# A change to a kernel

A Trainium2 kernel in raw Bass. Each change is traced through the code before it is run; then its result is given, and at the end why.

## The kernel

This version passes the check below. Parts that the changes do not touch are left out, as marked.

~~~python
import numpy as np
import concourse.bass as bass
from concourse import mybir
from contextlib import ExitStack
B, S, E = 4, 512, 128
H, D = 16, 64
T = 128
NT = S // T
PAIRS = H // 2
UNITS = PAIRS * B
HALF = [slice(0, D), slice(D, 2 * D)]
def self_attention(nc, banks, attn_t, xT, w_qkv, b_qk, causal, ident_f, later, later_in):
    f32, f32r, bf16 = mybir.dt.float32, mybir.dt.float32r, mybir.dt.bfloat16
    ALU, ACT, AX = mybir.AluOpType, mybir.ActivationFunctionType, mybir.AxisListType
    ctx = ExitStack()
    with ctx:
        sb = lambda name, shape, dt=f32: ctx.enter_context(nc.sbuf_tensor(name, shape, dt))
        sem = lambda name: ctx.enter_context(nc.semaphore(name))
        x_t = sb("x_t", [128, B * S])
        x_hi = sb("x_hi", [128, B * S], f32r)
        x_lo = sb("x_lo", [128, B * S], f32r)
        w_all = sb("w_all", [128, PAIRS, 3, 2 * D])
        w_hi = sb("w_hi", [128, PAIRS, 2, 2 * D], f32r)
        w_lo = sb("w_lo", [128, PAIRS, 2, 2 * D], f32r)
        bias_qk = sb("bias_qk", [128, 2, PAIRS])
        neg_mask = sb("neg_mask", [128, S])
        unused = sb("unused", [128, 2, NT, S], bf16)
        ident_r = sb("ident_r", [128, 128])
        ones64 = sb("ones64", [128, D])
        ones_r = sb("ones_r", [128, 128], f32r)
        q_hi, q_lo, k_hi, k_lo = (sb(n, [128, 2, S], f32r) for n in ("q_hi", "q_lo", "k_hi", "k_lo"))
        v_nat = sb("v_nat", [128, 4, NT, 2 * D])
        neg_max = sb("neg_max", [128, 2, NT, 128])
        shift = sb("shift", [128, 2, S], f32r)
        probs = sb("probs", [128, 2, 2560])
        p_sum = sb("p_sum", [128, 2, 2, S - T])
        ln_sum = sb("ln_sum", [128, S])
        r_near = sb("r_near", [128, S])
        r_neg = sb("r_neg", [128, S])
        st = banks[:, 0:2, :]
        mx = banks[:, 2:4, :]
        aux = [banks[:, 4, :], banks[:, 5, :]]
        o_ps = banks[:, 6, :]
        su = banks[:, 7, :]
        x_in = [sem(f"x_in{b}") for b in range(B)]
        w_in, w_rest_in, const_in = sem("w_in"), sem("w_rest_in"), sem("const_in")
        x_hi_out, x_lo_out, w_hi_out, w_lo_out, filled = (
            sem("x_hi_out"), sem("x_lo_out"), sem("w_hi_out"), sem("w_lo_out"), sem("filled"))
        q_done, k_done, v_done, rows_done = sem("q_done"), sem("k_done"), sem("v_done"), sem("rows_done")
        max_done, st_done, o_done, sum_done = sem("max_done"), sem("st_done"), sem("o_done"), sem("sum_done")
        qh_out, kh_out, v_out, rows_out, exp_out = (
            sem("qh_out"), sem("kh_out"), sem("v_out"), sem("rows_out"), sem("exp_out"))
        ln_out, near_out = sem("ln_out"), sem("near_out")
        ql_out, kl_out, max_out, err_out, neg_out, o_out = (
            sem("ql_out"), sem("kl_out"), sem("max_out"), sem("err_out"), sem("neg_out"), sem("o_out"))
        masked, added, summed = sem("masked"), sem("added"), sem("summed")
        CONSTS = 16 * 3
        AT, STEP = (0, 1024, 1792, 1792 + 256), (512, 384, 384, 384)
        GROUPS = (((0, 0),), ((1, 0),), ((2, 0), (3, 256)))
        FILLS = (((3, 0),), ((2, 0),), ((1, 0), (0, 256)))
        def has(v):
            return 0 <= v < UNITS
        def place(v):
            return v // PAIRS, v % PAIRS
        def p_of(v, j, h, lo, hi):
            at = AT[j] + h * STEP[j]
            return probs[:, v % 2, at + lo:at + hi]
        block = ctx.enter_context(nc.Block())
        @block.tensor
        def _(pe):
            mm = nc.tensor.matmul
            def maxima(v, k):
                if k == 0:
                    pe.wait_ge(qh_out, v + 1)
                    pe.wait_ge(kh_out, v + 1)
                if v or k:
                    pe.wait_ge(max_out, 3 * v + k)
                for i, at in FILLS[k]:
                    n = (i + 1) * T
                    for h in (0, 1):
                        last = mm(mx[:, h, at:at + n], q_hi[HALF[h], v % 2, i * T:(i + 1) * T], k_hi[HALF[h], v % 2, 0:n],
                                  start=True, stop=True)
                last.then_inc(max_done, 1)
            def scores(v, g):
                par = v % 2
                if g == 0:
                    pe.wait_ge(ql_out, v + 1)
                    pe.wait_ge(kl_out, v + 1)
                if v or g:
                    pe.wait_ge(exp_out, 3 * v + g)
                for j, at in GROUPS[g]:
                    ks, n = slice(j * T, (j + 1) * T), S - j * T
                    for c, (k, q) in enumerate(((k_hi, q_hi), (k_hi, q_lo), (k_lo, q_hi))):
                        for h in (0, 1):
                            mm(st[:, h, at:at + n], k[HALF[h], par, ks], q[HALF[h], par, j * T:S],
                               start=(c == 0), stop=False)
                    if g == 0:
                        pe.wait_ge(rows_out, v + 1)
                    for h in (0, 1):
                        last = mm(st[:, h, at:at + n], ones_r[HALF[h], :], shift[HALF[h], par, j * T:S],
                                  start=False, stop=True)
                last.then_inc(st_done, 1)
            def rows(v):
                pe.wait_ge(max_out, 3 * v + 3)
                if v >= 2:
                    pe.wait_ge(neg_out, v - 1)
                for i in range(NT):
                    last = nc.tensor.transpose(su[:, i * T:(i + 1) * T], neg_max[:, v % 2, i, :], ident_r[:, :])
                last.then_inc(rows_done, 1)
            def sums(v):
                pe.wait_ge(summed, v + 1)
                if v + 1 >= UNITS:
                    pe.wait_ge(neg_out, v)
                for h in (0, 1):
                    mm(su[HALF[h], 0:T], ones64[:, :], p_of(v, 0, h, 0, T), start=True, stop=True)
                for h in (0, 1):
                    last = mm(su[HALF[h], T:S], ones64[:, :], p_sum[:, v % 2, h, :], start=True, stop=True)
                last.then_inc(sum_done, 1)
            def weigh(v, blocks):
                if blocks[0] == 0:
                    pe.wait_ge(masked, 3 * v + 3)
                    pe.wait_ge(v_out, v + 1)
                    if v:
                        pe.wait_ge(o_out, v)
                for j in blocks:
                    for h in (0, 1):
                        last = mm(o_ps[HALF[h], j * T:S], v_nat[:, v % 4, j, HALF[h]], p_of(v, j, h, 0, S - j * T),
                                  start=(j == 0), stop=(j == NT - 1))
                if blocks[-1] == NT - 1:
                    last.then_inc(o_done, 1)
            def values(v):
                b, p = place(v)
                if v:
                    pe.wait_ge(kl_out, v)
                elif v == 0:
                    pe.wait_ge(x_in[0], 16)
                if p == 0 and b:
                    pe.wait_ge(x_in[b], 16)
                for i in range(NT):
                    last = mm(aux[1][:, i * T:(i + 1) * T], x_t[:, b * S + i * T:b * S + (i + 1) * T],
                              w_all[:, p, 2, :], start=True, stop=True)
                last.then_inc(v_done, 1)
            def project(v):
                b, p = place(v)
                xs = slice(b * S, (b + 1) * S)
                if b == 0:
                    pe.wait_ge(w_lo_out, p + 1)
                if p == 0:
                    pe.wait_ge(x_lo_out, b + 1)
                if v:
                    pe.wait_ge(ql_out, v)
                for w, done in ((0, q_done), (1, k_done)):
                    if w == 1:
                        pe.wait_ge(v_out, v + 1)
                    mm(aux[w], w_hi[:, p, w, :], x_hi[:, xs], start=True, stop=False)
                    mm(aux[w], w_hi[:, p, w, :], x_lo[:, xs], start=False, stop=False)
                    mm(aux[w], w_lo[:, p, w, :], x_hi[:, xs], start=False, stop=True).then_inc(done, 1)
            def slot(u):
                if has(u):
                    scores(u, 0)
                if has(u + 1):
                    maxima(u + 1, 0)
                if has(u - 1):
                    sums(u - 1)
                if has(u):
                    scores(u, 1)
                if has(u - 1):
                    weigh(u - 1, (0,))
                if has(u + 1):
                    maxima(u + 1, 1)
                if has(u):
                    scores(u, 2)
                if has(u - 1):
                    weigh(u - 1, (1,))
                if has(u + 2):
                    values(u + 2)
                if has(u + 1):
                    maxima(u + 1, 2)
                if has(u - 1):
                    weigh(u - 1, (2, 3))
                if has(u + 2):
                    project(u + 2)
                if has(u + 1):
                    rows(u + 1)
            pe.wait_ge(w_in, 16)
            pe.wait_ge(const_in, CONSTS)
            pe.wait_ge(filled, 1)
            for u in range(-2, UNITS + 1):
                if u == -1:
                    pe.wait_ge(w_rest_in, 16)
                slot(u)
        @block.scalar
        def _(act):
            act.preload_act_table_set("natural_log_exp_and_others")
            def split_x(b):
                act.wait_ge(x_in[b], 16)
                nc.scalar.copy(x_hi[:, b * S:(b + 1) * S], x_t[:, b * S:(b + 1) * S]).then_inc(x_hi_out, 1)
            def exponentials(v, g):
                act.wait_ge(st_done, 3 * v + g + 1)
                j, n = GROUPS[g][0][0], STEP[g]
                nc.scalar.activation(probs[:, v % 2, AT[j]:AT[j] + 2 * n].rearrange("p (h s) -> p h s", h=2),
                                     st[:, :, 0:n], ACT.Exp, scale=D ** -0.5).then_inc(exp_out, 1)
            def slot(u):
                if has(u):
                    act.wait_ge(rows_done, u + 1)
                    nc.scalar.copy(shift[:, u % 2, :], su).then_inc(rows_out, 1)
                    exponentials(u, 0)
                if has(u - 1):
                    act.wait_ge(sum_done, u)
                    nc.scalar.activation(ln_sum[:, :], su, ACT.Ln).then_inc(ln_out, 1)
                if has(u):
                    exponentials(u, 1)
                if has(u - 1):
                    act.wait_ge(ln_out, u)
                    if u >= 2:
                        act.wait_ge(neg_out, u - 1)
                    nc.scalar.activation(r_near[:, :], ln_sum[:, :], ACT.Exp, scale=-1.0).then_inc(near_out, 1)
                if has(u):
                    exponentials(u, 2)
                if has(u + 2):
                    v = u + 2
                    p = place(v)[1]
                    act.wait_ge(v_done, v + 1)
                    nc.scalar.copy(v_nat[:, v % 4, :, :].rearrange("p i d -> p (i d)"), aux[1]).then_inc(v_out, 1)
                    for w, (done, dst, out) in enumerate(((q_done, q_hi, qh_out), (k_done, k_hi, kh_out))):
                        act.wait_ge(done, v + 1)
                        nc.scalar.activation(dst[:, v % 2, :], aux[w], ACT.Identity,
                                             bias=bias_qk[:, w, p:p + 1]).then_inc(out, 1)
            split_x(0)
            act.wait_ge(const_in, CONSTS)
            for u in range(-2, UNITS + 1):
                slot(u)
                if u % PAIRS == 2 and u // PAIRS + 1 < B:
                    split_x(u // PAIRS + 1)
        @block.vector
        def _(dve):
            V = nc.vector
            def split_x(b):
                dve.wait_ge(x_hi_out, b + 1)
                xs = slice(b * S, (b + 1) * S)
                V.tensor_tensor(x_lo[:, xs], x_t[:, xs], x_hi[:, xs].bitcast(f32), ALU.subtract).then_inc(x_lo_out, 1)
            def maxima(v, k):
                if k == 0 and v >= 2:
                    dve.wait_ge(rows_done, v - 1)
                dve.wait_ge(max_done, 3 * v + k + 1)
                for i, at in FILLS[k]:
                    n = (i + 1) * T
                    for h in (0, 1):
                        last = V.tensor_tensor_reduce(
                            out=unused[:, h, i, 0:n], in0=mx[:, h, at:at + n], in1=neg_mask[:, S - n:S], scale=-1.0,
                            scalar=3.0e38, op0=ALU.add, op1=ALU.min, accum_out=neg_max[:, v % 2, i, h * D:h * D + 1])
                last.then_inc(max_out, 1)
            def low_halves(v):
                p = place(v)[1]
                for w, ready, hi, lo, out in ((0, qh_out, q_hi, q_lo, ql_out), (1, kh_out, k_hi, k_lo, kl_out)):
                    dve.wait_ge(ready, v + 1)
                    V.scalar_tensor_tensor(
                        out=lo[:, v % 2, :], in0=aux[w], scalar=bias_qk[:, w, p:p + 1],
                        in1=hi[:, v % 2, :].bitcast(f32), op0=ALU.add, op1=ALU.subtract).then_inc(out, 1)
            def slot(u):
                if has(u + 1):
                    low_halves(u + 1)
                    maxima(u + 1, 0)
                    maxima(u + 1, 1)
                if has(u - 1):
                    dve.wait_ge(near_out, u)
                    V.tensor_tensor(su, su, r_near[:, :], ALU.mult).then_inc(err_out, 1)
                if has(u + 1):
                    maxima(u + 1, 2)
                if has(u - 1):
                    b, p = place(u - 1)
                    dve.wait_ge(err_out, u)
                    if u >= 2:
                        dve.wait_ge(o_out, u - 1)
                    V.scalar_tensor_tensor(out=r_neg[:, :], in0=su, scalar=2.0, in1=r_near[:, :],
                                           op0=ALU.subtract, op1=ALU.mult).then_inc(neg_out, 1)
                    dve.wait_ge(neg_out, u)
                    dve.wait_ge(o_done, u)
                    V.scalar_tensor_tensor(out=attn_t[:, p, b * S:(b + 1) * S], in0=o_ps, scalar=-1.0,
                                           in1=r_neg[:, :], op0=ALU.mult, op1=ALU.mult).then_inc(o_out, 1)
            split_x(0)
            dve.wait_ge(const_in, CONSTS)
            dve.wait_ge(filled, 1)
            for u in range(-1, UNITS + 1):
                slot(u)
                if u % PAIRS == 2 and u // PAIRS + 1 < B:
                    split_x(u // PAIRS + 1)
        @block.gpsimd
        def _(pool):
            def split_w(p):
                if p == 0:
                    pool.wait_ge(w_in, 16)
                elif p == 1:
                    pool.wait_ge(w_rest_in, 16)
                qk = w_all[:, p, 0:2, :]
                nc.gpsimd.tensor_copy(w_hi[:, p, :, :], qk).then_inc(w_hi_out, 1)
                pool.wait_ge(w_hi_out, p + 1)
                nc.gpsimd.tensor_tensor(w_lo[:, p, :, :], qk, w_hi[:, p, :, :].bitcast(f32),
                                        ALU.subtract).then_inc(w_lo_out, 1)
            def causal(blk, pattern):
                return nc.gpsimd.affine_select(out=blk, in_=blk, compare_op=ALU.is_ge, fill=0.0, base=0,
                                               pattern=pattern + [[1, T]], channel_multiplier=-1)
            def slot(u):
                if u + 3 < PAIRS:
                    split_w(u + 3)
                if not has(u):
                    return
                p, acc = probs[:, u % 2, :], p_sum[:, u % 2, :, :]
                heads = lambda j, lo, hi: p[:, AT[j]:AT[j] + 2 * STEP[j]].rearrange(
                    "p (h s) -> p h s", h=2)[:, :, lo:hi] if j < 3 else p[:, AT[2]:AT[2] + 2 * STEP[2]].rearrange(
                    "p (h s) -> p h s", h=2)[:, :, 256 + lo:256 + hi]
                for j in (0, 1):
                    pool.wait_ge(exp_out, 3 * u + j + 1)
                    causal(heads(j, 0, T), [[0, 2]]).then_inc(masked, 1)
                pool.wait_ge(masked, 3 * u + 2)
                if u >= 2:
                    pool.wait_ge(sum_done, u - 1)
                nc.gpsimd.tensor_tensor(acc[:, :, :], heads(0, T, S), heads(1, 0, S - T), ALU.add).then_inc(added, 1)
                pool.wait_ge(exp_out, 3 * u + 3)
                for j in (2, 3):
                    last = causal(heads(j, 0, T), [[0, 2]])
                last.then_inc(masked, 1)
                pool.wait_ge(masked, 3 * u + 3)
                pool.wait_ge(added, 2 * u + 1)
                nc.gpsimd.tensor_tensor(acc[:, :, T:], acc[:, :, T:], heads(2, 0, 2 * T), ALU.add).then_inc(added, 1)
                pool.wait_ge(added, 2 * u + 2)
                nc.gpsimd.tensor_tensor(acc[:, :, 2 * T:], acc[:, :, 2 * T:], heads(3, 0, T), ALU.add).then_inc(summed, 1)
            split_w(0)
            nc.gpsimd.memset(ones64[:, :], 1.0)
            nc.gpsimd.memset(ones_r[:, :].bitcast(f32), 1.0)
            nc.gpsimd.memset(neg_max[:, :, :, :], 0.0).then_inc(filled, 1)
            for u in range(-2, UNITS):
                slot(u)
        @block.sync
        def _(sp):
            sp.dma_start(w_all[:, 0, :, :], w_qkv[:, 0, :, :]).then_inc(w_in, 16)
            for b in range(B):
                sp.dma_start(x_t[:, b * S:(b + 1) * S], xT[:, b * S:(b + 1) * S]).then_inc(x_in[b], 16)
                if b == 0:
                    sp.dma_start(bias_qk[:, :, :], b_qk).then_inc(const_in, 16)
                    sp.dma_start(neg_mask[:, :], causal).then_inc(const_in, 16)
                    sp.dma_start(ident_r[:, :], ident_f).then_inc(const_in, 16)
                    sp.dma_start(w_all[:, 1:, :, :], w_qkv[:, 1:, :, :]).then_inc(w_rest_in, 16)
            for dst, src in later:
                sp.dma_start(dst, src).then_inc(later_in, 16)
HX, DK = 16, 8
C = 77
F = 128
EPS = 1e-5
def rest_of_layer(nc, banks, attn_t, consts, consts_in, x_nat, out):
    wo_s, bo_s, bv_s, ctx_s, wx_s, hmask, gmask, id_f, id_b, fk_s, sc_s, fb_s = consts
    f32, bf16, i32 = mybir.dt.float32, mybir.dt.bfloat16, mybir.dt.int32
    ALU, ACT, AX = mybir.AluOpType, mybir.ActivationFunctionType, mybir.AxisListType
    ctx = ExitStack()
    with ctx:
        sb = lambda name, shape, dt=f32: ctx.enter_context(nc.sbuf_tensor(name, shape, dt))
        sem = lambda name: ctx.enter_context(nc.semaphore(name))
        two = lambda name, shape, dt=f32: [sb(f"{name}{j}", shape, dt) for j in range(2)]
# ... lines 359 to 377 left out
        q2_t = two("q2_t", [128, S])
        mx = two("mx", [128, HX])
        ex = two("ex", [128, HX, C])
        p_t = sb("p_t", [C, 2, HX, T])
# ... lines 382 to 387 left out
        y_b = two("y_b", [128, S], bf16)
        scores = banks[:, 4:8, 0:4 * C].rearrange("p b (h k) -> p b h k", h=4)
        own = [banks[:, 2, :], banks[:, 3, :]]
        wo_ps = [banks[:, 4, :], banks[:, 5, :]]
        tp = [banks[:, 0, :], banks[:, 1, :]]
        tpb = [banks[:, j, 0:S // 2].bitcast(bf16) for j in range(2)]
        PER = 2 * (3 + 1 + 3 + 1 + 8 + 4)
        TWO_PER_TILE, ACT_PARTS = 2 * 2 * NT, 3 * 2 * NT
        (x_nat_in, kv_done, kv_out, heads_out, wo_done, wo_out, y_done, var_out, rstd_out, norm_out, xt_done,
         xt_out, q2_done, q2_out, sc_done, sc_out, max2_out, exp2_out, pt_done, pt_act_out, pt_dve_out, pv_done, o2_out,
         y2_done, quant_out, xqt_done, xqt_out, y3_done, y3_out, link_done, passed2, ffn_k_out, halves_out) = (
            sem(n + "_x") for n in ("""x_nat_in kv_done kv_out heads_out wo_done wo_out y_done var_out rstd_out
            norm_out xt_done xt_out q2_done q2_out sc_done sc_out max2_out exp2_out pt_done pt_act_out pt_dve_out pv_done
            o2_out y2_done quant_out xqt_done xqt_out y3_done y3_out link_done passed2 ffn_k_out halves_out""").split())
        stored = sem("stored")
        LOADS = 16 * len(consts)
        block = ctx.enter_context(nc.Block())
        @block.sync
        def _(sp):
            sp.dma_start(x_s[:, :, :, :], x_nat).then_inc(x_nat_in, 16)
            with sp.Fori(0, B // 2) as it:
                for j in (0, 1):
                    n = it * 2 + j
                    sp.wait_ge(norm_out, it * 6 + (4 + j + 1))
                    sp.dma_start(out[n, :, :, :], y_out[:, bass.ds(n, 1), :, :].rearrange("p o i e -> p (o i) e")
                                 ).then_inc(stored, 16)
            sp.wait_ge(stored, 16 * B)
        @block.tensor
        def _(pe):
            mm = nc.tensor.matmul
            pe.wait_ge(consts_in, LOADS)
            mm(own[0][:, 0:B * C], wx_s[:, 1, :], ctx_s[:, :, :].rearrange("p b k -> p (b k)"),
               start=True, stop=True).then_inc(kv_done, 1)
            for b in range(B):
                last = mm(own[1][0:C, b * E:(b + 1) * E], ctx_s[:, b, :], wx_s[:, 2, :], start=True, stop=True)
            last.then_inc(kv_done, 1)
            for p in range(PAIRS):
                last = mm(tp[0][:, 0:1], wo_s[:, p, :], bv_s[:, p:p + 1], start=(p == 0), stop=(p == PAIRS - 1))
            last.then_inc(kv_done, 1)
            pe.wait_ge(kv_out, 2)
            def four(dst, lhs, rhs, done, transpose=False):
                for i in range(NT):
                    sl = slice(i * T, (i + 1) * T)
                    if transpose:
                        last = nc.tensor.transpose(dst[:, sl], lhs(i), rhs)
                    else:
                        last = mm(dst[:, sl], lhs(i), rhs, start=True, stop=True)
                last.then_inc(done, 1)
            J = (0, 1)
            def project(it):
                for j in J:
                    for p in range(PAIRS):
                        last = mm(wo_ps[j], wo_s[:, p, :], attn_t[:, p, (it * 2 + j) * S:(it * 2 + j + 1) * S],
                                  start=(p == 0), stop=(p == PAIRS - 1))
                    last.then_inc(wo_done, 1)
            def round(it):
                n = lambda j: it * 2 + (j + 1)
                for j in J:
                    pe.wait_ge(wo_out, n(j))
                    four(own[j], lambda i: y_t[j][:, i * T:(i + 1) * T], id_f[:, :], y_done, True)
                for j in J:
                    pe.wait_ge(norm_out, it * 6 + (j + 1))
                    four(own[j], lambda i: xn[j][:, i, :], id_f[:, :], xt_done, True)
                for j in J:
                    pe.wait_ge(xt_out, n(j))
                    mm(own[j], wx_s[:, 0, :], r_s[j][:, :, :].rearrange("p i e -> p (i e)"),
                       start=True, stop=True).then_inc(q2_done, 1)
                pe.wait_ge(q2_out, n(1))
                pe.wait_ge(heads_out, n(1))
                def score(t):
                    j, i = divmod(t, NT)
                    for g in (0, 1):
                        if t > 0:
                            pe.wait_ge(sc_out, it * TWO_PER_TILE + (2 * t + g - 1))
                        for c in (2 * g, 2 * g + 1):
                            last = mm(banks[:, 4 + c, 0:4 * C], q2_t[j][:, i * T:(i + 1) * T],
                                      k_heads[j][:, 4 * c:4 * c + 4, :].rearrange("p h k -> p (h k)"),
                                      start=True, stop=True)
                        last.then_inc(sc_done, 1)
                def transposes(t, f):
                    for h in range(4):
                        last = nc.tensor.transpose(tp[f % 2][0:C, h * T:(h + 1) * T], ex[t % 2][:, 4 * f + h, :],
                                                   id_f[:, :])
                    last.then_inc(pt_done, 1)
                def weigh(t, part):
                    j, i = divmod(t, NT)
                    for a in range(4):
                        for g in range(4):
                            last = mm(own[part][32 * g:32 * g + 32, i * T:(i + 1) * T],
                                      (gm_c[:, a, :], v_heads[j][:, g, a, :])[part], p_t[:, t % 2, 4 * g + a, :],
                                      start=(a == 0), stop=(a == 3))
                    return last
                score(0)
                for t in range(2 * NT + 1):
                    if t + 1 < 2 * NT:
                        score(t + 1)
                    for part in (0, 1):
                        if t < 2 * NT:
                            if part == 0:
                                pe.wait_ge(exp2_out, it * (2 * NT) + (t + 1))
                            if part == 1 or t > 0:
                                pe.wait_ge(pt_act_out, it * ACT_PARTS + (3 * t - 1 + 2 * part))
                            transposes(t, 2 * part)
                            if part == 1:
# ... lines 492 to 522 left out
        def _(act):
            copy = nc.scalar.copy
            act.wait_ge(kv_done, 1)
            copy(k2_s[:, :, :].rearrange("p b k -> p (b k)"), own[0][:, 0:B * C]).then_inc(kv_out, 1)
            act.wait_ge(kv_done, 2)
            copy(v2_s[:, :, :].rearrange("p b e -> p (b e)"), own[1][0:C, :]).then_inc(kv_out, 1)
            act.wait_ge(consts_in, LOADS)
            act.wait_ge(kv_done, 3)
            nc.scalar.activation(bias_y[:, :], tp[0][:, 0:1], ACT.Identity, bias=bo_s[:, 0:1]).then_inc(kv_out, 1)
            act.wait_ge(kv_out, 3)
            with act.Fori(0, B // 2) as it:
                J = (0, 1)
                n = lambda j: it * 2 + (j + 1)
                for j in J:
                    act.wait_ge(wo_done, n(j))
                    nc.scalar.activation(y_t[j][:, :], wo_ps[j], ACT.Identity, bias=bias_y[:, 0:1]).then_inc(wo_out, 1)
                for j in J:
                    act.wait_ge(xt_done, n(j))
                    copy(r_s[j][:, :, :].rearrange("p i e -> p (i e)"), own[j]).then_inc(xt_out, 1)
                for j in J:
                    act.wait_ge(q2_done, n(j))
                    copy(q2_t[j][:, :], own[j]).then_inc(q2_out, 1)
                for t in range(2 * NT):
                    act.wait_ge(sc_out, it * TWO_PER_TILE + (2 * t + 2))
                    nc.scalar.activation(ex[t % 2][:, :, :], ex[t % 2][:, :, :], ACT.Exp,
                                         scale=DK ** -0.5).then_inc(exp2_out, 1)
                    for f in (0, 2, 3):
                        act.wait_ge(pt_done, it * (8 * NT) + (4 * t + f + 1))
                        copy(p_t[:, t % 2, 4 * f:4 * f + 4, :],
                             tp[f % 2][0:C, :].rearrange("p (h s) -> p h s", h=4)).then_inc(pt_act_out, 1)
                for j in J:
                    act.wait_ge(xqt_done, n(j))
                    copy(xq_t[j][:, :], tpb[j]).then_inc(xqt_out, 1)
                for j in J:
                    act.wait_ge(y3_done, n(j))
                    act.wait_ge(ffn_k_out, 1)
                    nc.scalar.activation(y_b[j][:, :], own[j], ACT.Copy, scale=sc_p[:, 0:1]).then_inc(y3_out, 1)
        @block.gpsimd
        def _(pool):
            nc.gpsimd.memset(halves[:, :], -0.5).then_inc(halves_out, 1)
            pool.wait_ge(halves_out, 1)
            with pool.Fori(0, B // 2) as it:
                for l in range(3):
                    for j in (0, 1):
                        c = it * 6 + (2 * l + j + 1)
                        pool.wait_ge(var_out, c)
                        nc.gpsimd.tensor_tensor(rstd[j][:, :], var_e[j][:, :], halves[:, :], ALU.pow).then_inc(rstd_out, 1)
        @block.vector
        def _(dve):
            V = nc.vector
            made = [0, None]
            def link(ins):
                made[0] += 1
                ins.then_inc(link_done, 1)
                dve.wait_ge(link_done, made[0] if made[1] is None else made[1] + made[0])
                dve.sem_inc(passed2, 1)
            def chain(steps, batches=(0, 1)):
                before = [None] * 2
                for step in steps:
                    for j in batches:
                        if before[j] is not None:
                            dve.wait_ge(link_done, before[j] if made[1] is None else made[1] + before[j])
                            dve.sem_inc(passed2, 1)
                        step(j).then_inc(link_done, 1)
                        made[0] += 1
                        before[j] = made[0]
            def rounding(src, scale_r, v, m):
                return (
                    lambda j: V.tensor_scalar(v(j), src(j), scale_r, None, ALU.mult),
                    lambda j: V.tensor_single_scalar(m(j).bitcast(i32), v(j).bitcast(i32), 0x7F800000, ALU.bitwise_and),
                    lambda j: V.tensor_scalar(m(j), m(j), 2.0 ** -6, 1.5 * 2 ** 20, ALU.max, ALU.mult),
                    lambda j: V.tensor_tensor(v(j), v(j), m(j), ALU.add),
                    lambda j: V.tensor_tensor(v(j), v(j), m(j), ALU.subtract),
                    lambda j: V.tensor_tensor(m(j), v(j), v(j), ALU.mult),
                    lambda j: V.tensor_scalar(m(j), m(j), 448.0 ** 2, 3.0e38, ALU.is_gt, ALU.mult),
                    lambda j: V.tensor_scalar(m(j), m(j), 3.0e38, 0.0, ALU.mult, ALU.mult))
            def bn(j):
                for i in range(NT):
                    last = V.bn_stats(out=stats[j][:, i, :], in_=r_s[j][:, i, :])
                return last
            def aggregate(j):
                for i in range(NT):
                    last = V.bn_aggr(out=mv[j][:, i, :], in_=stats[j][:, i, :])
                return last
            def layernorm(*residual):
                chain(residual + (bn, aggregate))
                for j in (0, 1):
                    dve.wait_ge(link_done, made[1] + made[0] - 1 + j)
                    dve.sem_inc(passed2, 1)
                    V.tensor_scalar(var_e[j][:, :], mv[j][:, :, 1], EPS, None, ALU.add).then_inc(var_out, 1)
            dve.wait_ge(consts_in, LOADS)
            V.tensor_copy(gm_c[:, :, :], gmask[0:C, :, :])
# ... lines 615 to 617 left out
            dve.wait_ge(link_done, made[0])
            V.tensor_tensor(fkq[:, :], qv[0][:, 0:F], qm[0][:, 0:F], ALU.add).then_inc(ffn_k_out, 1)
            dve.wait_ge(kv_out, 2)
            dve.wait_ge(x_nat_in, 16)
            base = made[0]
            with dve.Fori(0, B // 2) as it:
                made[0] = base
                made[1] = it * PER
                J = (0, 1)
# ... lines 627 to 638 left out
                def add_heads(j):
                    dve.wait_ge(y_done, n(j))
                    return V.tensor_tensor(flat(r_s[j]), own[j],
                                           x_s[:, bass.ds(it * 2 + j, 1), :, :].rearrange("p o i e -> p (o i e)"), ALU.add)
# ... lines 643 to 650 left out
                def evacuate(t):
                    dve.wait_ge(pt_done, it * (8 * NT) + (4 * t + 2))
                    V.tensor_copy(p_t[:, t % 2, 4:8, :],
                                  tp[1][0:C, :].rearrange("p (h s) -> p h s", h=4)).then_inc(pt_dve_out, 1)
                def normalise(j):
                    dve.wait_ge(pv_done, it * (2 * NT) + NT * (j + 1))
                    link(V.reciprocal(rs2[j][:, :], own[0]))
                    V.tensor_tensor(y_t[j][:, :], own[1], rs2[j][:, :], ALU.mult).then_inc(o2_out, 1)
                for t in range(2 * NT):
# ... lines 660 to 665 left out
                    for g in (0, 1):
# ... lines 667 to 670 left out
                        V.tensor_tensor(ex[t % 2][:, 8 * g:8 * g + 8, :].rearrange("p (b h) k -> p b h k", b=2),
                                        scores[:, 2 * g:2 * g + 2, :, :],
                                        half(mx[t % 2], g).unsqueeze(3).broadcast_to([128, 2, 4, C]),
                                        ALU.subtract).then_inc(sc_out, 1)
                    if t == NT + 1:
                        normalise(0)
                evacuate(2 * NT - 1)
                normalise(1)
                def add_context(j):
                    dve.wait_ge(y2_done, n(j))
                    return V.tensor_tensor(flat(r_s[j]), own[j], flat(xn[j]), ALU.add)
                def add_bias(j):
                    dve.wait_ge(y3_out, n(j))
                    return V.tensor_tensor(xq[j][:, :].rearrange("p (i e) -> p i e", i=NT),
                                           y_b[j][:, :].rearrange("p (i e) -> p i e", i=NT),
                                           fb_s[:, :].unsqueeze(1).broadcast_to([128, NT, F]), ALU.add)
                def add_ffn(j):
                    return V.tensor_tensor(flat(r_s[j]), xq[j][:, :], flat(xn[j]), ALU.add)
                for l in (1, 2):
                    if l == 2:
                        chain((lambda j: V.tensor_copy(x_b[j][:, :], flat(xn[j])),)
                              + rounding(lambda j: x_b[j][:, :], sc_r[:, 0:1], lambda j: qv[j][:, :], lambda j: qm[j][:, :]))
                        for j in J:
                            dve.wait_ge(link_done, made[1] + made[0] - 1 + j)
                            dve.sem_inc(passed2, 1)
                            V.tensor_tensor(xq[j][:, :], qv[j][:, :], qm[j][:, :], ALU.add).then_inc(quant_out, 1)
                        layernorm(add_bias, add_ffn)
                    else:
# ... lines 699 to 708 left out
_INS = ["xT", "w_qkv", "b_qk", "b_v", "causal", "ident", "x_nat", "wo", "b_o", "ctx_t", "w_x", "head_mask",
        "group_mask", "ident_f", "ffn_k", "scales", "ffn_b"]
def program(nc, a, out):
    ctx = ExitStack()
    with ctx:
        banks = ctx.enter_context(nc.psum_tensor("banks", [128, 8, 512], mybir.dt.float32))
        attn_t = ctx.enter_context(nc.sbuf_tensor("attn_t", [128, PAIRS, B * S], mybir.dt.float32))
        f32, bf16 = mybir.dt.float32, mybir.dt.bfloat16
        consts, later = [], []
        for name, shape, dt in (("wo", [128, PAIRS, E], f32), ("b_o", [128, 1], f32), ("b_v", [128, PAIRS], f32),
# ... lines 719 to 722 left out
            t = ctx.enter_context(nc.sbuf_tensor(name + "_s", shape, dt))
            consts.append(t)
            later.append((t[tuple(slice(None) for _ in shape)], a[name]))
        consts_in = ctx.enter_context(nc.semaphore("consts_in"))
        self_attention(nc, banks, attn_t, a["xT"], a["w_qkv"], a["b_qk"], a["causal"], a["ident_f"], later, consts_in)
        rest_of_layer(nc, banks, attn_t, consts, consts_in, a["x_nat"], out)
def kernel(**inputs):
# ... lines 730 to 758 left out
    a = {k: nc.dram_tensor(k, lay[k].shape, mybir.dt.from_np(lay[k].dtype), kind="ExternalInput").ap() for k in _INS}
    out = nc.dram_tensor("out", (B, T, NT, E), mybir.dt.float32, kind="ExternalOutput").ap()
# ... lines 761 to 764 left out
~~~

## The check

Each version is built for the chip and then run in the instruction-level simulator with its race detector on. The run must end, and the outputs must be finite and agree with the reference within bounds. A version can fail by a data race, a semaphore race, a deadlock, NaN or inf, wrong values, a read of memory that it has not written, or a refusal by the build. The simulator fills memory that was never written with NaN and refuses most reads of bytes that still belong to an earlier tile.

## Change 1, to the kernel above

~~~diff
--- before.py
+++ after.py
@@ -24,11 +24,11 @@
         w_lo = sb("w_lo", [128, PAIRS, 2, 2 * D], f32r)
         bias_qk = sb("bias_qk", [128, 2, PAIRS])
         neg_mask = sb("neg_mask", [128, S])
-        unused = sb("unused", [128, 2, NT, S], bf16)
+        unused = sb("unused", [128, 2, S], bf16)
         ident_r = sb("ident_r", [128, 128])
         ones64 = sb("ones64", [128, D])
         ones_r = sb("ones_r", [128, 128], f32r)
-        q_hi, q_lo, k_hi, k_lo = (sb(n, [128, 2, S], f32r) for n in ("q_hi", "q_lo", "k_hi", "k_lo"))
+        q_hi, q_lo, k_hi, k_lo = (sb(n, [128, 3, S], f32r) for n in ("q_hi", "q_lo", "k_hi", "k_lo"))
         v_nat = sb("v_nat", [128, 4, NT, 2 * D])
         neg_max = sb("neg_max", [128, 2, NT, 128])
         shift = sb("shift", [128, 2, S], f32r)
@@ -73,16 +73,18 @@
                 if k == 0:
                     pe.wait_ge(qh_out, v + 1)
                     pe.wait_ge(kh_out, v + 1)
+                    if v:
+                        pe.wait_ge(rows_out, v)
                 if v or k:
                     pe.wait_ge(max_out, 3 * v + k)
                 for i, at in FILLS[k]:
                     n = (i + 1) * T
                     for h in (0, 1):
-                        last = mm(mx[:, h, at:at + n], q_hi[HALF[h], v % 2, i * T:(i + 1) * T], k_hi[HALF[h], v % 2, 0:n],
+                        last = mm(mx[:, h, at:at + n], q_hi[HALF[h], v % 3, i * T:(i + 1) * T], k_hi[HALF[h], v % 3, 0:n],
                                   start=True, stop=True)
                 last.then_inc(max_done, 1)
             def scores(v, g):
-                par = v % 2
+                par = v % 3
                 if g == 0:
                     pe.wait_ge(ql_out, v + 1)
                     pe.wait_ge(kl_out, v + 1)
@@ -97,89 +99,90 @@
                     if g == 0:
                         pe.wait_ge(rows_out, v + 1)
                     for h in (0, 1):
-                        last = mm(st[:, h, at:at + n], ones_r[HALF[h], :], shift[HALF[h], par, j * T:S],
+                        last = mm(st[:, h, at:at + n], ones_r[HALF[h], :], shift[HALF[h], v % 2, j * T:S],
                                   start=False, stop=True)
                 last.then_inc(st_done, 1)
             def rows(v):
                 pe.wait_ge(max_out, 3 * v + 3)
-                if v >= 2:
-                    pe.wait_ge(neg_out, v - 1)
                 for i in range(NT):
-                    last = nc.tensor.transpose(su[:, i * T:(i + 1) * T], neg_max[:, v % 2, i, :], ident_r[:, :])
+                    last = nc.tensor.transpose(mx[:, 0, i * T:(i + 1) * T], neg_max[:, v % 2, i, :], ident_r[:, :])
                 last.then_inc(rows_done, 1)
             def sums(v):
                 pe.wait_ge(summed, v + 1)
-                if v + 1 >= UNITS:
-                    pe.wait_ge(neg_out, v)
+                if has(v + 3):
+                    pe.wait_ge(v_out, v + 4)
+                elif v:
+                    pe.wait_ge(o_out, v)
                 for h in (0, 1):
                     mm(su[HALF[h], 0:T], ones64[:, :], p_of(v, 0, h, 0, T), start=True, stop=True)
                 for h in (0, 1):
                     last = mm(su[HALF[h], T:S], ones64[:, :], p_sum[:, v % 2, h, :], start=True, stop=True)
                 last.then_inc(sum_done, 1)
-            def weigh(v, blocks):
-                if blocks[0] == 0:
-                    pe.wait_ge(masked, 3 * v + 3)
-                    pe.wait_ge(v_out, v + 1)
-                    if v:
-                        pe.wait_ge(o_out, v)
-                for j in blocks:
+            def weigh(v):
+                pe.wait_ge(masked, 3 * v + 3)
+                for j in range(NT):
                     for h in (0, 1):
                         last = mm(o_ps[HALF[h], j * T:S], v_nat[:, v % 4, j, HALF[h]], p_of(v, j, h, 0, S - j * T),
                                   start=(j == 0), stop=(j == NT - 1))
-                if blocks[-1] == NT - 1:
-                    last.then_inc(o_done, 1)
-            def values(v):
+                last.then_inc(o_done, 1)
+            def values(v, part):
                 b, p = place(v)
-                if v:
-                    pe.wait_ge(kl_out, v)
-                elif v == 0:
-                    pe.wait_ge(x_in[0], 16)
-                if p == 0 and b:
-                    pe.wait_ge(x_in[b], 16)
-                for i in range(NT):
-                    last = mm(aux[1][:, i * T:(i + 1) * T], x_t[:, b * S + i * T:b * S + (i + 1) * T],
-                              w_all[:, p, 2, :], start=True, stop=True)
-                last.then_inc(v_done, 1)
-            def project(v):
+                if part == 0:
+                    if v >= 4:
+                        pe.wait_ge(o_out, v - 3)
+                    if p == 0:
+                        pe.wait_ge(x_in[b], 16)
+                for i in (0, 1):
+                    for h in (0, 1):
+                        at, tile = (h + part) % 2, 2 * ((h + part) % 2) + i
+                        last = mm(banks[:, 6 + at, i * T:(i + 1) * T],
+                                  x_t[HALF[h], b * S + tile * T:b * S + (tile + 1) * T], w_all[HALF[h], p, 2, :],
+                                  start=(part == 0 and i == 0), stop=(part == 1), skip_group_check=True)
+                if part == 1:
+                    last.then_inc(v_done, 1)
+            def project(v, part):
                 b, p = place(v)
                 xs = slice(b * S, (b + 1) * S)
-                if b == 0:
-                    pe.wait_ge(w_lo_out, p + 1)
-                if p == 0:
-                    pe.wait_ge(x_lo_out, b + 1)
-                if v:
-                    pe.wait_ge(ql_out, v)
-                for w, done in ((0, q_done), (1, k_done)):
-                    if w == 1:
-                        pe.wait_ge(v_out, v + 1)
-                    mm(aux[w], w_hi[:, p, w, :], x_hi[:, xs], start=True, stop=False)
-                    mm(aux[w], w_hi[:, p, w, :], x_lo[:, xs], start=False, stop=False)
-                    mm(aux[w], w_lo[:, p, w, :], x_hi[:, xs], start=False, stop=True).then_inc(done, 1)
+                if part == 0:
+                    if b == 0:
+                        pe.wait_ge(w_lo_out, p + 1)
+                    if p == 0:
+                        pe.wait_ge(x_lo_out, b + 1)
+                    if v:
+                        pe.wait_ge(ql_out, v)
+                        pe.wait_ge(kl_out, v)
+                for c, (w, x) in enumerate(((w_hi, x_hi), (w_hi, x_lo), (w_lo, x_hi))):
+                    for h in (0, 1):
+                        qk = (h + part) % 2
+                        last = mm(aux[qk], w[HALF[h], p, qk, :], x[HALF[h], xs],
+                                  start=(part == 0 and c == 0), stop=(part == 1 and c == 2))
+                        if part == 1 and c == 2:
+                            last.then_inc((q_done, k_done)[qk], 1)
             def slot(u):
                 if has(u):
                     scores(u, 0)
                 if has(u + 1):
                     maxima(u + 1, 0)
-                if has(u - 1):
-                    sums(u - 1)
+                if has(u + 2):
+                    project(u + 2, 0)
+                    values(u + 2, 0)
                 if has(u):
                     scores(u, 1)
-                if has(u - 1):
-                    weigh(u - 1, (0,))
+                if u == -2:
+                    project(u + 2, 1)
                 if has(u + 1):
                     maxima(u + 1, 1)
+                if has(u + 2):
+                    values(u + 2, 1)
+                if has(u + 2) and u > -2:
+                    project(u + 2, 1)
                 if has(u):
                     scores(u, 2)
-                if has(u - 1):
-                    weigh(u - 1, (1,))
-                if has(u + 2):
-                    values(u + 2)
                 if has(u + 1):
                     maxima(u + 1, 2)
                 if has(u - 1):
-                    weigh(u - 1, (2, 3))
-                if has(u + 2):
-                    project(u + 2)
+                    sums(u - 1)
+                    weigh(u - 1)
                 if has(u + 1):
                     rows(u + 1)
             pe.wait_ge(w_in, 16)
@@ -203,29 +206,28 @@
             def slot(u):
                 if has(u):
                     act.wait_ge(rows_done, u + 1)
-                    nc.scalar.copy(shift[:, u % 2, :], su).then_inc(rows_out, 1)
+                    nc.scalar.copy(shift[:, u % 2, :], mx[:, 0, :]).then_inc(rows_out, 1)
                     exponentials(u, 0)
+                    exponentials(u, 1)
+                if has(u + 2):
+                    v = u + 2
+                    p = place(v)[1]
+                    act.wait_ge(v_done, v + 1)
+                    nc.scalar.copy(v_nat[:, v % 4, :, :].rearrange("p (k i) d -> p k (i d)", k=2),
+                                   banks[:, 6:8, 0:2 * T]).then_inc(v_out, 1)
+                    for w, (done, dst, out) in enumerate(((q_done, q_hi, qh_out), (k_done, k_hi, kh_out))):
+                        act.wait_ge(done, v + 1)
+                        nc.scalar.activation(dst[:, v % 3, :], aux[w], ACT.Identity,
+                                             bias=bias_qk[:, w, p:p + 1]).then_inc(out, 1)
+                if has(u):
+                    exponentials(u, 2)
                 if has(u - 1):
                     act.wait_ge(sum_done, u)
                     nc.scalar.activation(ln_sum[:, :], su, ACT.Ln).then_inc(ln_out, 1)
-                if has(u):
-                    exponentials(u, 1)
-                if has(u - 1):
                     act.wait_ge(ln_out, u)
                     if u >= 2:
                         act.wait_ge(neg_out, u - 1)
                     nc.scalar.activation(r_near[:, :], ln_sum[:, :], ACT.Exp, scale=-1.0).then_inc(near_out, 1)
-                if has(u):
-                    exponentials(u, 2)
-                if has(u + 2):
-                    v = u + 2
-                    p = place(v)[1]
-                    act.wait_ge(v_done, v + 1)
-                    nc.scalar.copy(v_nat[:, v % 4, :, :].rearrange("p i d -> p (i d)"), aux[1]).then_inc(v_out, 1)
-                    for w, (done, dst, out) in enumerate(((q_done, q_hi, qh_out), (k_done, k_hi, kh_out))):
-                        act.wait_ge(done, v + 1)
-                        nc.scalar.activation(dst[:, v % 2, :], aux[w], ACT.Identity,
-                                             bias=bias_qk[:, w, p:p + 1]).then_inc(out, 1)
             split_x(0)
             act.wait_ge(const_in, CONSTS)
             for u in range(-2, UNITS + 1):
@@ -247,28 +249,30 @@
                     n = (i + 1) * T
                     for h in (0, 1):
                         last = V.tensor_tensor_reduce(
-                            out=unused[:, h, i, 0:n], in0=mx[:, h, at:at + n], in1=neg_mask[:, S - n:S], scale=-1.0,
+                            out=unused[:, h, at:at + n], in0=mx[:, h, at:at + n], in1=neg_mask[:, S - n:S], scale=-1.0,
                             scalar=3.0e38, op0=ALU.add, op1=ALU.min, accum_out=neg_max[:, v % 2, i, h * D:h * D + 1])
                 last.then_inc(max_out, 1)
-            def low_halves(v):
+            def low_half(v, w):
                 p = place(v)[1]
-                for w, ready, hi, lo, out in ((0, qh_out, q_hi, q_lo, ql_out), (1, kh_out, k_hi, k_lo, kl_out)):
-                    dve.wait_ge(ready, v + 1)
-                    V.scalar_tensor_tensor(
-                        out=lo[:, v % 2, :], in0=aux[w], scalar=bias_qk[:, w, p:p + 1],
-                        in1=hi[:, v % 2, :].bitcast(f32), op0=ALU.add, op1=ALU.subtract).then_inc(out, 1)
+                ready, hi, lo, out = ((qh_out, q_hi, q_lo, ql_out), (kh_out, k_hi, k_lo, kl_out))[w]
+                dve.wait_ge(ready, v + 1)
+                V.scalar_tensor_tensor(
+                    out=lo[:, v % 3, :], in0=aux[w], scalar=bias_qk[:, w, p:p + 1],
+                    in1=hi[:, v % 3, :].bitcast(f32), op0=ALU.add, op1=ALU.subtract).then_inc(out, 1)
             def slot(u):
                 if has(u + 1):
-                    low_halves(u + 1)
                     maxima(u + 1, 0)
                     maxima(u + 1, 1)
+                if has(u + 2):
+                    low_half(u + 2, 0)
+                if has(u + 1):
+                    maxima(u + 1, 2)
+                if has(u + 2):
+                    low_half(u + 2, 1)
                 if has(u - 1):
+                    b, p = place(u - 1)
                     dve.wait_ge(near_out, u)
                     V.tensor_tensor(su, su, r_near[:, :], ALU.mult).then_inc(err_out, 1)
-                if has(u + 1):
-                    maxima(u + 1, 2)
-                if has(u - 1):
-                    b, p = place(u - 1)
                     dve.wait_ge(err_out, u)
                     if u >= 2:
                         dve.wait_ge(o_out, u - 1)
@@ -281,7 +285,7 @@
             split_x(0)
             dve.wait_ge(const_in, CONSTS)
             dve.wait_ge(filled, 1)
-            for u in range(-1, UNITS + 1):
+            for u in range(-2, UNITS + 1):
                 slot(u)
                 if u % PAIRS == 2 and u // PAIRS + 1 < B:
                     split_x(u // PAIRS + 1)
~~~

### Trace

1. Hunks in order.
- `unused` shrinks to [128,2,S] bf16. `q_hi, q_lo, k_hi, k_lo` grow to three slots.
- PE `maxima` gains a `rows_out` wait and indexes q/k by `v % 3`. `scores` uses par `v % 3`, with shift at `v % 2`.
- `rows` writes `mx[:, 0]` (bank 2) in place of su and loses its neg_out wait.
- `sums` waits on v_out or o_out. `weigh` becomes one piece without v_out/o_out waits.
- `values` and `project` split K into two 64-row halves and two parts. V moves to banks 6 and 7, columns 0:256.
- The PE slot order changes.
- ACT copies shift from bank 2, copies V from banks 6:8, and is reordered.
- DVE writes `unused` at `at`, splits `low_half`, and starts at u=-2.

2. Space. q/k grow by 4*512*4 = 8192 bytes per partition; `unused` falls from 8192 to 2048. Net is +2048. The printed self_attention tensors sum to 132416 and attn_t is 65536, together 197952. The trn2 figure is about 208 KiB = 212992. Shapes of most consts are left out in `program`, so the total cannot be closed; nothing printed exceeds the room.

3. `unused`: are the overlapping writes ordered? The widest writes are 0:512, 0:384, then 0:256 and 256:384, all in range. k=1 overlaps k=0, but DVE waits `max_done` 3v+2, and PE issues that fill only after `max_out` 3v+1, which the k=0 reduces increment. The same ring orders v+1 after v.

4. `values` arithmetic. Part 0: h=0 goes to bank 6, tiles 0,1; h=1 to bank 7, tiles 2,3. Part 1: h=0 goes to bank 7, tiles 2,3; h=1 to bank 6, tiles 0,1. Each tile thus receives both halves of K. Start is set only at part 0, i=0. The Trainium skill's PSUM page says that this clears the bits over the whole bank and the quadrants written. M=128, so all four quadrants are cleared; i=1 then overwrites and part 1 accumulates. Between the parts PE touches only banks 0 to 5, so no foreign start clears the bits. Result order: `"p (k i) d -> p k (i d)"` gives [128,2,256], equal to `banks[:, 6:8, 0:2 * T]`.

5. `project` arithmetic. Part 0 gives aux[0] half 0 and aux[1] half 1 over three terms; part 1 swaps. Start falls once per bank, stop at part 1, c=2. The increments go to k_done (h=0) and q_done (h=1), one each per unit. Matmul pairs share the same start partitions in both operands.

6. Do different row tiles hit one bank together? Neighbouring h matmuls alternate banks 4/5 or 6/7. At the seam, part 0 ends in bank 7 with h=1 and part 1 begins in bank 7 with h=0. At u=-2, `project(0,1)` lies between; at u=-1, `maxima(0,1)`; from u=0, scores and maxima. For project the seam is in bank 5, with at least the values matmuls between. Matmuls start and complete in program order, so the seam is not adjacent anywhere.

7. Banks 6/7 before `values`. For v=4 (u=2), `sums(0)` and `weigh(0)` ran in slot 1; the wait is o_out>=1, and that increment follows Ln, err_out, neg_out and the o_ps read. For v=20: o_out>=17, unit 16 complete. v=31: o_out>=28, unit 27. For v<4 no sums precede. What about the previous V copy? For v=1, `project(1,0)` just before waits ql_out and kl_out >=1, whose qh_out comes from an ACT instruction behind the V copy in ACT's strict FIFO. For v>=4, `sums(v-4)` also waited v_out>=v. Ordered.

8. `sums`/`weigh` after `values`. sums(0) in slot 1 waits v_out 4, so values(3) has been copied from both banks. sums(15) waits v_out 19; values(18) had waited o_out 15, so unit 14 has left su and o_ps. From unit 29: `pe.wait_ge(o_out, v)`, so sums(31) waits 31. weigh follows on the same queue. Its v_nat slot is covered by the v_out waits; units 29 to 31 follow sums(28), which waited 32. The ACT copy into slot v%4 is behind values(v), which waited for unit v-4's output. The removed waits are all covered.

9. Bank 2 for `rows`. rows(v) waits max_out 3v+3, so DVE has finished reading. The next `maxima(v+1,0)` waits rows_out v+1, the count after ACT copies unit v. For v=0 there is no earlier copy. neg_max reuse still waits rows_done v-1. ACT's read of bank 2 therefore meets neither PE nor DVE.

10. Three q/k slots. In slot u, ACT writes (u+2)%3 = (u-1)%3. The trigger q_done comes from project(u+2,1), behind scores(u-1,2) on PE. Unit u and u+1 hold the other two slots. DVE's low halves follow qh_out/kh_out and write the same index. aux is free because project waits ql_out and kl_out v. This closes without a gap.

11. ACT and DVE reuse. r_near waits neg_out u-1. ln_sum's next Ln needs sum_done, whose PE chain already has o_out for the previous unit, hence its near_out. probs parity: exponentials(u,0) needs scores(u,0), issued after sums(u-2) and weigh(u-2), so Pool's and PE's reads are over. shift parity: scores(u-2) precedes rows(u).

12. Deadlock, first trip: PE u=-2 runs project(0), values(0); ACT takes v_done 1, q_done 1, k_done 1; DVE slot -2 gives ql, kl. u=-1: maxima(0) proceeds, project(1,0) needs w_lo_out 2 from Pool slot -2, present. rows(0) frees ACT slot 0.

13. Middle trip, u=10. PE scores(10,1) needs exp(10,0). ACT then does exp(10,1) before waiting v_done 13, which PE raises before scores(10,2). scores(10,2) needs exp_out 32, given by exp(10,1). DVE maxima(11,1) precedes low_half(12,0), so maxima(11,2) gets max_out 35. sums(9) needs v_out 13 (already ACT's turn) and summed 10. Ln follows exp(10,2), whose scores are already issued. values(12,0) needs o_out 9 from DVE slot 9, whose inputs are all from slot 9. No cycle. Last: u=32 only drains unit 31; o_out 31 comes from DVE slot 31.

14. New batches: split_x(1) runs after slot 2 on ACT and DVE; project(8,0) in slot 6 waits x_lo_out 2, and values(8,0) waits x_in[1]. w_rest_in is waited at u=-1 before values(1).

15. Weighing: no fault survives. The riskiest access is V written into banks 6 and 7 between the output and sum groups; `pe.wait_ge(o_out, v - 3)` with `pe.wait_ge(v_out, v + 4)` closes it. Residual doubt is the unseen space total and the treatment of the split accumulation group. The forecast is a pass.

Verdict before the run: it passes the check (chance of passing: 86 in 100).

### Result

The version failed with a data race.

~~~text
PsumBankConflict: PSUM bank conflict (core 0): PE WRITE(banks) and the earlier PE WRITE(banks) both use PSUM bank 5, partitions 0-31, and nothing orders them: the earlier instruction is PE instruction #6 and engine PE is only synchronized with PE instructions through #0. PSUM collision: two Tensor Engine matmuls from different row tiles (stationary operands at SBUF partitions 64 and 0, tiling mode 64x128) write the same PSUM bank quadrant (partitions 0-127 and 0-127) without ordering. The PE array runs different row tiles of one tiling mode concurrently; on trn2 this is NRT error 1004 (PSUM_COLLISION) at 4 or more fp32 columns per matmul and silently wrong sums at 1-2 columns.
Prior Instruction I-62 :  PE Matmult out=[dt.float32@banks_set+2560:[[4096, 128], [1, 512]]] in=[dt.float32r@x_hi_set+131072:[[2048, 64], [1, 512]], dt.float32r@w_lo_set+131200:[[2048, 64], [1, 128]]] start_tensor_calc=False stop_tensor_calc=False tile_size=(64, 128) tile_position=(64, 0) 
Current Instruction I-68 :  PE Matmult out=[dt.float32@banks_set+2560:[[4096, 128], [1, 512]]] in=[dt.float32r@x_hi_set:[[2048, 64], [1, 512]], dt.float32r@w_hi_set+128:[[2048, 64], [1, 128]]] start_tensor_calc=False stop_tensor_calc=False tile_size=(64, 128) tile_position=(0, 0) 
~~~

## Trying a fix

The earlier write, PE instruction #6 (I-62), is the last matmul of `project(0, 0)`: c=2, h=1, `w_lo` from partition 64, into `aux[1]`, bank 5. I-68 opens `project(0, 1)`: c=0, h=0, `qk = (h + part) % 2` = 1, partition 0, bank 5 again. Only four value matmuls stand between, and PE has synchronized through #0. Step 6 took that gap and program order for safety, but different row tiles run concurrently. Splitting K with banks swapped between parts set this off. `values` has the same slip in banks 6 and 7. Before part 1, PE must wait for part 0's completion. `values(v, 0)` ends part 0 in every slot, so one increment there covers both functions. Across units, the `ql_out` and `kl_out` waits already order the tiles.

~~~diff
--- before.py
+++ after.py
@@ -55,4 +55,5 @@
             sem("ql_out"), sem("kl_out"), sem("max_out"), sem("err_out"), sem("neg_out"), sem("o_out"))
         masked, added, summed = sem("masked"), sem("added"), sem("summed")
+        part_done = sem("part_done")
         CONSTS = 16 * 3
         AT, STEP = (0, 1024, 1792, 1792 + 256), (512, 384, 384, 384)
@@ -133,4 +134,6 @@
                     if p == 0:
                         pe.wait_ge(x_in[b], 16)
+                else:
+                    pe.wait_ge(part_done, v + 1)
                 for i in (0, 1):
                     for h in (0, 1):
@@ -139,6 +142,5 @@
                                   x_t[HALF[h], b * S + tile * T:b * S + (tile + 1) * T], w_all[HALF[h], p, 2, :],
                                   start=(part == 0 and i == 0), stop=(part == 1), skip_group_check=True)
-                if part == 1:
-                    last.then_inc(v_done, 1)
+                last.then_inc((part_done, v_done)[part], 1)
             def project(v, part):
                 b, p = place(v)
@@ -152,4 +154,6 @@
                         pe.wait_ge(ql_out, v)
                         pe.wait_ge(kl_out, v)
+                else:
+                    pe.wait_ge(part_done, v + 1)
                 for c, (w, x) in enumerate(((w_hi, x_hi), (w_hi, x_lo), (w_lo, x_hi))):
                     for h in (0, 1):
~~~

Each `values(v, 0)` raises `part_done` once, after `project(v, 0)` in queue order, so v + 1 covers both first parts before either second part starts. The awaited matmuls are already issued, so the self-wait cannot deadlock, and later increments follow the waits. One semaphore is added and no memory. The remaining risk is a fault hidden by this early stop, in the reordered slots or the split accumulation groups; the other waits recount as complete. Chance of passing: 87 in 100.

The patched version passed the check.

The pass confirms the cause; it does not test the two waits apart, and the patched version was not run on a chip. The patch cures the fault: each second part waits for the first parts' completion. The shared count orders slightly more than needed, since `project(v, 1)` also waits for `values(v, 0)`, which uses banks 6 and 7. The split in halves, the three q/k slots and the new slot order all stay.

## Why change 1 failed

The PSUM page of the Trainium skill gives the rule that decides the case: different row tiles may not access one PSUM bank at the same time, and software must synchronise them. Before the change, `project` and `values` contracted all 128 rows, so no bank there passed from one row tile to another.

On a chip, simultaneous writes of 4 or more fp32 columns per matmul give error 1004, as message and page both say. Whether this pair still overlaps after four intervening matmuls is not run.

The trace in hindsight. Step 6 asked the right question and named bank 5, then closed it wrongly: "Matmuls start and complete in program order, so the seam is not adjacent anywhere." The TensorE page reports tiles running concurrently, with starts about 4 ns apart, beside in-order completion. So order in the queue does not keep two row tiles apart. A search for a wait on part 0's completion between the parts would have found none at u=-2: `pe.wait_ge(x_in[b], 16)` in `values` waits for a DMA; in `project`, `ql_out` and `kl_out` are waited only in part 0 and only `if v`.

Step 6 also looked only at the last and first matmuls. Bank 4 passes from h=0 to h=1, and bank 6 does likewise in `values`, so all four banks change row tile.

Step 15 repeated the mistake when it said that no fault survives. The 64-row matmuls in `maxima` and `scores` offered a contrast: they keep one row tile per bank, because the bank follows `h`.

To carry over. When a change makes different row tiles of one tiling mode write the same quadrant of one PSUM bank, accumulating or not, list the writers of each bank and quadrant by tiling mode and start partition of their SBUF operands and require a completion wait or an explicit drain wherever the row tile changes within one mode; matmul program order and intervening matmuls do not count as either.
